# A change to a kernel

A Trainium2 kernel in raw Bass for eight cores. Each change is traced through the code before it is run; then its result is given, and at the end why.

## The inputs

From the reference program:

~~~python
kernel_name = 'mk_flamingo_gated_d1_seqx_r8_4e82dc'
~~~

The reference program's inputs, by name, type and shape, before any split over the cores:

~~~text
x: float32 [128, 64, 128]
ctx_1024: float32 [128, 64, 128]
mask_BxS2_bf1: bool [128, 64]
g_xattn: float32 [1]
g_ffn: float32 [1]
L0_xattn_gm: float32 [128]
L0_xattn_bm: float32 [128]
L0_xattn_gl: float32 [128]
L0_xattn_bl: float32 [128]
L0_xattn_Wq: float32 [128, 1024]
L0_xattn_Wk: float32 [128, 1024]
L0_xattn_Wv: float32 [128, 1024]
L0_xattn_Wo: float32 [1024, 128]
L0_ffn_U1: float32 [128, 32]
L0_ffn_V1: float32 [32, 512]
L0_ffn_b1: float32 [512]
L0_ffn_U2: float32 [512, 32]
L0_ffn_V2: float32 [32, 128]
L0_ffn_b2: float32 [128]
~~~

## The kernel

This version passes the check below. Parts that the changes do not touch are left out, as marked.

~~~python
from contextlib import ExitStack
import numpy as np
import concourse.bass as bass
from concourse import mybir
F32 = mybir.dt.float32
F32R = mybir.dt.float32r
BF16 = mybir.dt.bfloat16
U8 = mybir.dt.uint8
ALU = mybir.AluOpType
ACT = mybir.ActivationFunctionType
AX_X = mybir.AxisListType.X
NCORES = 8
P = 128
EPS = 1e-5
MASKED = 3.0e38
WARMING = 15
KEPT_WARM = 3
THIRDS = 3
FIRST = 1
GM, BM, GL, BL, G_XATTN, G_FFN, B1 = 0, 1, 2, 3, 4, 5, 6
GAMMA, BETA, B2 = 0, 1, 2
def flamingo_gated_block(
# ... lines 23 to 36 left out
):
    NG, _, GB, D = kv_in.shape
    NB = NG * GB
    F = mask.shape[0] // NB
    Q = P - F
    KV = F + Q
    NC = 2 * wqkT.shape[3]
    H = 2 * NC
    DH = P // 2
    R3, DFF = v1.shape
    FC, RANK = u2.shape[1:]
    GT = GB * Q
    TG = GT // P
    HB = NC // 2
    W2 = H * Q // 2
    SCALE = float(DH) ** -0.5
    N_COLS, N_ROWS = cols.shape[1], rows.shape[1]
    assert D == P and Q == DH and W2 == 512 and 2 * GT == 512 and FC == 4 and NG == 4 and TG == 2
    assert R3 == THIRDS * RANK and FC * RANK == P
    def wait(eng, sem, count):
        if count > 0:
            eng.wait_ge(sem, count)
    with ExitStack() as stack:
        def sb(name, shape, dt=F32):
            return stack.enter_context(nc.sbuf_tensor(name, shape, dt))
        def sem(name):
            return stack.enter_context(nc.semaphore(name))
# ... lines 64 to 82 left out
        u_lo = sb("u_lo", [P, 2, H, GB, Q], F32R)
        yT = sb("yT", [P, GT])
        v1_stack = sb("v1_stack", [R3, DFF], F32R)
        u1_sb = sb("u1_sb", [P, R3])
        u1_hi = sb("u1_hi", [P, R3], F32R)
        u1_lo = sb("u1_lo", [P, R3], F32R)
        u2_sb = sb("u2_sb", [P, FC, RANK])
        v2_sb = sb("v2_sb", [P, D])
        ident = sb("ident", [P, P])
# ... lines 92 to 111 left out
        rsum = sb("rsum", [P, 2, NC])
        v1_sb = w_qk[0:R3, 1, 0:FC, :].rearrange("p c d -> p (c d)")
        gelu = w_qk[:, :, :, :].rearrange("p a (c t) d -> p a c (t d)", c=FC)
        xhat = w_vo[:, 0, :, :]
        x1_b2 = w_vo[:, 1, :, :]
        pt_first = x1[:, :, :].rearrange("p t d -> p (t d)")
        fin = raw[:, 0:NB // 2, :]
        ones = tT[:, 1, 0, 0:4, :].rearrange("p h q -> p (h q)").bitcast(BF16)
        xT_hi = a_lo[:, 0:2 * TG, :].rearrange("p (e t) d -> p e (t d)", e=2)
        xT_lo = a_lo[:, 2 * TG:4 * TG, :].rearrange("p (e t) d -> p e (t d)", e=2)
        r_stack = a_lo[0:R3, 4 * TG:6 * TG, :].rearrange("p (e t) d -> p e (t d)", e=2)
        b_sum = (raw[:, NB // 2:NB // 2 + 4, :], raw[:, NB // 2 + 4:NB // 2 + 8, :], kv[:, 1, :, :], kvT[:, 0, :, :])
        u_last = tT[:, 0, :, :, :].rearrange("p b h q -> p (b h q)").rearrange("p (h b q) -> p h b q", h=H, b=GB)
        s_sb = kv[:, 0, :, :].rearrange("p (e t) d -> p e (t d)", e=2)
        r_mid, r_end = slice(RANK, 2 * RANK), slice(2 * RANK, R3)
        def of_unit(tile, n):
            return tile[:, 4 * n:4 * (n + 1), :]
        def tiles_of(i):
            first = TG * i if i < NG - 1 else TG * (NG - 1) + i - (NG - 1)
            return range(first, first + (TG if i < NG - 1 else 1))
        def in_pair(i):
            first = tiles_of(i)[0] % TG
            return min(i, NG - 1) % 2, slice(first, first + len(tiles_of(i)))
        def by_head(bank):
            return bank[:, :].rearrange("p (c d) -> p c d", d=D)
        bank = [stack.enter_context(nc.psum_tensor(f"bank{n}", [P, 512], F32)) for n in range(8)]
        sc_bank, tr_bank, u_bank, t_bank, y_bank = bank[0:2], bank[2:4], bank[4:6], bank[6], bank[7]
        FOLD_A = bank[0:4]
        T0_BANKS = [bank[n] for n in (4, 5, 6, 7)]
        T0_ON_ACT = (0, 2, 4, 5, 6)
        KVT_BANKS = [t_bank, tr_bank[0], y_bank, t_bank]
        FOLD_B = [bank[n] for n in (4, 5, 7, 5)]
        XT_BANKS = [t_bank, t_bank, t_bank, y_bank, y_bank]
        YN_BANKS = [t_bank, t_bank, y_bank]
        Y_LAST = bank[0:2]
        H_BANKS = [(bank[n], bank[n + 1]) for n in (2, 2, 2, 0)]
        s_bank = bank[4]
        O_BANKS = [bank[n] for n in (5, 5, 5, 5, 6)]
        raw_in = [sem(f"raw_in{n}") for n in range(3)]
        wqk_in = [sem(f"wqk_in{n}") for n in range(2)]
        wvo_in = sem("wvo_in")
        cols_in = sem("cols_in")
        rows_in = sem("rows_in")
        mask_in = sem("mask_in")
        ffn_w_in = sem("ffn_w_in")
        x_in_done = sem("x_in_done")
        ones_done = sem("ones_done")
        ident_zero = sem("ident_zero")
        ident_done = sem("ident_done")
        var_consts = sem("var_consts")
        gates_done = sem("gates_done")
# ... lines 163 to 204 left out
        y_last_done = sem("y_last_done")
        x1_done = sem("x1_done")
        x1_stats = sem("x1_stats")
        x1_mean_var = sem("x1_mean_var")
# ... lines 209 to 214 left out
        xT_hi_done = sem("xT_hi_done")
        xT_lo_done = sem("xT_lo_done")
        ffn_hi_done = sem("ffn_hi_done")
        ffn_lo_done = sem("ffn_lo_done")
        r_done = sem("r_done")
        r_hi_done = sem("r_hi_done")
        r_lo_done = sem("r_lo_done")
        h_done = sem("h_done")
        s_done = sem("s_done")
        s_out = sem("s_out")
        gelu_done = sem("gelu_done")
# ... lines 226 to 228 left out
        RAW_OF = (0, 1, 2, 2)
        block = stack.enter_context(nc.Block())
        @block.sync
        def _(sp):
            sp.dma_start(raw[:, 0:GB, :], kv_in[0]).then_inc(raw_in[0], 16)
            sp.dma_start(col[:, :], cols).then_inc(cols_in, 16)
            sp.dma_start(w_qk[:, :, NC // 2:NC, :], wqkT[1]).then_inc(wqk_in[1], 16)
            sp.dma_start(raw[:, GB:2 * GB, :], kv_in[1]).then_inc(raw_in[1], 16)
            for i, w in enumerate((wvT, wo)):
                sp.dma_start(w_vo[:, i, :, :], w).then_inc(wvo_in, 16)
            sp.dma_start(raw[:, 2 * GB:NB, :].rearrange("p (g b) d -> p g b d", b=GB),
                         kv_in[2:NG].rearrange("g p b d -> p g b d")).then_inc(raw_in[2], 16)
            sp.wait_ge(fold_a, 4)
            for dst, src in ((u1_sb[:, :], u1), (v1_sb, v1), (u2_sb[:, :, :], u2), (v2_sb[:, :], v2)):
                sp.dma_start(dst, src).then_inc(ffn_w_in, 16)
            sp.wait_ge(u_done, 2 * FIRST)
            sp.dma_start(x1[:, :, :], x_in).then_inc(x_in_done, 16)
            for i in range(NG + 1):
                tiles = slice(tiles_of(i)[0], tiles_of(i)[-1] + 1)
                sp.wait_ge(fin_done, i + 1)
                sp.dma_start(out[:, tiles, :], fin[:, tiles, :]).then_inc(stored, 16)
            sp.wait_ge(stored, 16 * (NG + 1))
        @block.tensor
        def _(pe):
            def split3(dst, w_hi, w_lo, m_hi, m_lo, first=True, last=True):
                pe.matmul(dst, w_hi, m_hi, start=first, stop=False)
                pe.matmul(dst, w_hi, m_lo, start=False, stop=False)
                return pe.matmul(dst, w_lo, m_hi, start=False, stop=last)
            def fold(dst, n, j, left, right):
                c, rows_of = 4 * (n // 2) + j, slice(DH * (n % 2), DH * (n % 2 + 1))
                return pe.matmul(dst[:, j * P:(j + 1) * P], left[rows_of, c, :], right[rows_of, c, :],
                                 start=True, stop=True)
# ... lines 261 to 273 left out
            def t_pair(dst, g, p):
                for n in range(2):
                    h = 2 * p + n
                    mm = split3(dst[:, n * GT:(n + 1) * GT], a_hi[:, h, :], a_lo[:, h, :],
                                latT_hi[:, g % 2, :, :].rearrange("p b q -> p (b q)"),
                                latT_lo[:, g % 2, :, :].rearrange("p b q -> p (b q)"))
                return mm
            def t_first(p):
                if p == 0:
                    pe.wait_ge(latT_lo_done, 1)
                if p % 2 == 0:
                    pe.wait_ge(a_lo_done, p // 2 + 1)
                if p == 2:
                    pe.wait_ge(kvT_out, 2)
                elif p >= 4:
                    pe.wait_ge(t0_out_act if p % 2 == 0 else t0_out_dve, (p - 4) // 2 + 1)
                t_pair(T0_BANKS[p % 4], 0, p).then_inc(t0_done, 1)
            def scores(s, h):
                g, k = s // GB, s % GB
                if g == 0:
                    if k == 0:
                        pe.wait_ge(t0_out_act, 2 if h == 0 else len(T0_ON_ACT))
                        pe.wait_ge(t0_out_dve, 2 if h == 0 else NC - len(T0_ON_ACT))
                elif k == 0 and h == 0:
                    pe.wait_ge(t_out, NC * g)
                wait(pe, exp_done, 2 * (s - 1) + h + 1)
                for n in range(HB):
                    c = HB * h + n
# ... lines 302 to 305 left out
            def t_beside(g, p):
                if p == 0:
                    pe.wait_ge(latT_lo_done, g + 1)
                    if g == 1:
                        pe.wait_ge(t0_out_act, len(T0_ON_ACT))
                    elif g == 2:
                        pe.wait_ge(t_out, NC)
                    else:
                        pe.wait_ge(kvT_out, 2 * g + 2)
                else:
                    pe.wait_ge(t_out, NC * (g - 1) + p)
                    if p == NC - 2:
                        wait(pe, x1_done, g - 2)
                t_pair(t_bank, g, p).then_inc(t_done, 1)
            def u_half(s, h):
                e, b = s // GB % 2, s % GB
                if s == 0 and h == 0:
                    pe.wait_ge(kv_done, 1)
                elif h == 0 and (s == FIRST or b == 0):
                    pe.wait_ge(kv_lo_done, s // GB + 1)
                pe.wait_ge(pT_lo_done, 2 * s + h + 1)
                if s == 0:
                    pe.wait_ge(b_lo_done, 4 if h else 1)
                wait(pe, u_lo_done if s <= NB - GB else u_hi_done, 2 * (s - 1) + h + 1)
                half = slice(h * W2, (h + 1) * W2)
                if s < FIRST:
                    mm = pe.matmul(u_bank[h][:, :], kv[:, 0, b, :], pt_first[:, half], start=True, stop=True)
                else:
                    mm = split3(u_bank[h][:, :], kv_hi[:, e, b, :], kv_lo[:, e, b, :], pt_hi[:, half], pt_lo[:, half])
                mm.then_inc(u_done, 1)
            def p_transposes(s, h):
                if s == 0 and h == 0:
                    pe.wait_ge(kvT_out, 4)
                wait(pe, pT_lo_done, 2 * (s - 1) + h + 1)
                pe.wait_ge(probs_done, 2 * s + h + 1)
                for n in range(HB):
                    mm = pe.transpose(tr_bank[h][:, n * P:(n + 1) * P], probs[:, s % 2, HB * h + n, :], ident[:, :])
                mm.then_inc(pT_done, 1)
            def y_quarter(g, c):
                if c == 0:
                    wait(pe, yT_out, g)
                    if g == 0:
                        pe.wait_ge(b_lo_done, 4)
                        pe.wait_ge(kvT_out, 6)
                pe.wait_ge(u_lo_done, 2 * GB * (g + 1) - (1 if c < 2 else 0))
                for h in range(H // 4 * c, H // 4 * (c + 1)):
                    mm = split3(y_bank[:, 0:GT], b_hi[:, h, :], b_lo[:, h, :],
                                u_hi[:, g % 2, h, :, :].rearrange("p b q -> p (b q)"),
                                u_lo[:, g % 2, h, :, :].rearrange("p b q -> p (b q)"),
# ... lines 355 to 357 left out
            def y_transposes(g):
                pe.wait_ge(yT_out, g + 1)
                if g == 0:
                    pe.wait_ge(t_out, NC * (g + 2) + 6)
                elif g == 1:
                    pe.wait_ge(xT_lo_done, 1)
                for t in range(TG):
                    mm = pe.transpose(YN_BANKS[g][:, t * P:(t + 1) * P], yT[:, t * P:(t + 1) * P], ident[:, :])
                mm.then_inc(y_nat, 1)
            def y_last(t, n):
                pe.wait_ge(u_hi_done, 2 * (NB - GB + 2 * (t + 1)) - 1 + n)
                if n == 0:
                    pe.wait_ge(exp_done, 2 * NB - 1 + t)
                    pe.wait_ge(b_sum_done, 4)
                for h in range(H // 2 * n, H // 2 * (n + 1)):
                    mm = pe.matmul(Y_LAST[t][:, 0:D],
                                   u_last[:, h, 2 * t:2 * t + 2, :].rearrange("p b q -> p (b q)"), b_sum[h // 4][:, h % 4, :],
                                   start=(h == 0), stop=(h == H - 1))
                if n == 1:
                    mm.then_inc(y_last_done, 1)
            def x_transposes(i):
                pe.wait_ge(xhat_done, i + 1)
                if i == 0:
                    pe.wait_ge(t_out, NC * (NG - 1))
                elif i < NG - 1:
                    pe.wait_ge(r_lo_done, i)
                elif i == NG:
                    pe.wait_ge(xT_lo_done, NG)
                for tile in tiles_of(i):
                    t = tile % TG
                    mm = pe.transpose(XT_BANKS[i][:, t * P:(t + 1) * P], xhat[:, tile, :], ident[:, :])
                mm.then_inc(xT_done, 1)
            def r_product(g):
                if g == 0:
                    pe.wait_ge(ffn_lo_done, 2)
                    pe.wait_ge(x1_done, 2)
                pe.wait_ge(xT_lo_done, g + 1 if g < NG - 1 else NG + 1)
                split3(XT_BANKS[g][0:R3, GT:2 * GT], u1_hi[:, :], u1_lo[:, :], xT_hi[:, g % 2, :],
                       xT_lo[:, g % 2, :]).then_inc(r_done, 1)
            def h_half(g, n):
                if n == 0:
                    pe.wait_ge(r_lo_done, g + 1)
                if g == 0:
                    pe.wait_ge(pT_lo_done, 2 * NB - 1 + n)
                elif g == 3:
                    pe.wait_ge(x1_done, NG + n)
                else:
                    pe.wait_ge(gelu_done, FC * (g - 1) + 2 * (n + 1))
                for i in range(2):
                    c = slice((2 * n + i) * P, (2 * n + i + 1) * P)
                    mm = pe.matmul(H_BANKS[g][n][:, i * GT:(i + 1) * GT], v1_stack[:, c], r_stack[:, g % 2, :],
                                   start=True, stop=True)
                mm.then_inc(h_done, 1)
            def s_product(g):
                pe.wait_ge(gelu_done, FC * (g + 1))
                if g == 0:
                    pe.wait_ge(u_hi_done, 2 * NB - 1)
                else:
                    pe.wait_ge(s_out, g)
                for c in range(FC):
                    mm = pe.matmul(s_bank[c * RANK:(c + 1) * RANK, 0:GT], u2_sb[:, c, :], gelu[:, g % 2, c, :],
                                   start=True, stop=True)
                mm.then_inc(s_done, 1)
            def ffn_out(i):
                pe.wait_ge(s_out, i + 1)
                if i == 0:
                    pe.wait_ge(u_hi_done, 2 * NB)
                elif i < NG:
                    pe.wait_ge(fin_done, i)
                for tile in tiles_of(i):
                    t = tile % TG
                    mm = pe.matmul(O_BANKS[i][:, t * P:(t + 1) * P], s_sb[:, in_pair(i)[0], t * P:(t + 1) * P],
                                   v2_sb[:, :], start=True, stop=True)
                mm.then_inc(o_done, 1)
            def b_fold(m):
                if m == 0:
                    pe.wait_ge(wvo_in, 32)
                    pe.wait_ge(t0_out_act, 4)
                else:
                    pe.wait_ge(b_lo_done, 2)
                    pe.wait_ge(t0_out_dve, NC - len(T0_ON_ACT))
                for j in range(4):
                    for n in (2 * m, 2 * m + 1):
                        mm = fold(FOLD_B[n], n, j, w_vo[:, 0, :, :], w_vo[:, 1, :, :])
                        if j == 3:
                            mm.then_inc(fold_b, 1)
            def a_fold(m):
                pe.wait_ge(wqk_in[m], 16)
                for j in range(4):
                    for n in (2 * m, 2 * m + 1):
                        mm = fold(FOLD_A[n], n, j, w_qk[:, 0, :, :], w_qk[:, 1, :, :])
                        if j == 3:
                            mm.then_inc(fold_a, 1)
            def keep_warm(n):
                for _ in range(n):
                    pe.matmul(y_bank[:, :], ones[:, 0:P], ones[:, :], start=True, stop=True)
            pe.wait_ge(ones_done, 1)
            keep_warm(18)
# ... lines 456 to 589 left out
            y_quarter(2, 1)
            r_product(0)
            u_half(12, 0)
            u_half(12, 1)
# ... lines 594 to 608 left out
            y_last(0, 1)
            r_product(1)
            y_transposes(2)
            u_half(15, 0)
            u_half(15, 1)
            h_half(0, 0)
            y_last(1, 0)
            h_half(0, 1)
            y_last(1, 1)
            h_half(1, 0)
            x_transposes(2)
            x_transposes(3)
            s_product(0)
            h_half(1, 1)
            r_product(2)
            x_transposes(4)
            ffn_out(0)
            r_product(3)
            h_half(2, 0)
            h_half(2, 1)
            s_product(1)
            h_half(3, 0)
            h_half(3, 1)
            ffn_out(1)
            s_product(2)
            s_product(3)
            ffn_out(2)
            ffn_out(3)
            ffn_out(4)
        @block.scalar
        def _(act):
            def kvT_rows(g):
                return KVT_BANKS[g][:, :].rearrange("p (b f) -> p b f", b=GB)
            def latents(g):
                e = g % 2
                wait(act, scores_done, 2 * GB * (g - 1))
                if g == 0:
                    act.wait_ge(cols_in, 16)
                act.wait_ge(kvT_done, g + 1)
                act.activation(latT_hi[:, e, :, :], kvT_rows(g)[:, :, F:KV], ACT.Identity, scale=col[:, GL:GL + 1],
                               bias=col[:, BL:BL + 1]).then_inc(latT_hi_done, 1)
                act.activation(kvT[:, e, :, F:KV], kvT_rows(g)[:, :, F:KV], ACT.Identity, scale=col[:, GL:GL + 1],
                               bias=col[:, BL:BL + 1]).then_inc(kvT_out, 1)
            def context(g):
                act.activation(kvT[:, g % 2, :, 0:F], kvT_rows(g)[:, :, 0:F], ACT.Identity, scale=col[:, GM:GM + 1],
                               bias=col[:, BM:BM + 1]).then_inc(kvT_out, 1)
            def a_hi_part(n):
                act.wait_ge(fold_a, n + 1)
                act.activation(of_unit(a_hi, n), by_head(FOLD_A[n]), ACT.Copy, scale=SCALE).then_inc(a_hi_done, 1)
            def t_to_sbuf(src, e, p):
                return act.activation(tT[:, e, :, 2 * p:2 * p + 2, :].rearrange("p b h q -> p h b q"),
                                      src[:, :].rearrange("p (h b q) -> p h b q", h=2, b=GB), ACT.Copy)
            def t_first(p):
                act.wait_ge(t0_done, p + 1)
                t_to_sbuf(T0_BANKS[p % 4], 0, p).then_inc(t0_out_act, 1)
            def t_beside(g, p):
                if p == 0:
                    wait(act, scores_done, 2 * GB * (g - 1))
                act.wait_ge(t_done, NC * (g - 1) + p + 1)
                t_to_sbuf(t_bank, g % 2, p).then_inc(t_out, 1)
            def exp_half(s, h):
                e = s % 2
                act.wait_ge(max_done, 2 * s + h + 1)
                wait(act, pT_done, 2 * (s - 2) + h + 1)
                for n in range(HB):
                    c = HB * h + n
                    mm = act.activation(probs[:, e, c, :], sc_bank[h][:, n * P:(n + 1) * P], ACT.Exp,
                                        bias=neg_max[:, e, c:c + 1], accum_out=sums[:, e, c:c + 1])
                mm.then_inc(exp_done, 1)
            def pt_hi_half(s, h):
                wait(act, u_done, 2 * (s - 1) + h + 1)
                act.wait_ge(pT_done, 2 * s + h + 1)
                act.activation(pt_hi[:, h * W2:(h + 1) * W2], tr_bank[h][:, :], ACT.Copy).then_inc(pT_hi_done, 1)
            def u_hi_half(s, h):
                if s == 2 * GB and h == 0:
                    act.wait_ge(y_done, 1)
                if s == NB - GB and h == 0:
                    act.wait_ge(scores_done, 2 * (NB - GB))
                act.wait_ge(u_done, 2 * s + h + 1)
                heads = slice(H // 2 * h, H // 2 * (h + 1))
                dst = u_hi[:, s // GB % 2, heads, s % GB, :] if s < NB - GB else u_last[:, heads, s % GB, :]
                act.activation(dst, u_bank[h][:, :].rearrange("p (h q) -> p h q", q=Q), ACT.Copy).then_inc(u_hi_done, 1)
            def y_to_sbuf(g):
                act.wait_ge(y_done, g + 1)
                wait(act, y_nat, g)
                act.activation(yT[:, :], y_bank[:, 0:GT], ACT.Copy).then_inc(yT_out, 1)
            def b_hi_part(n):
                act.wait_ge(fold_b, n + 1)
                act.activation(of_unit(b_hi, n), by_head(FOLD_B[n]), ACT.Copy).then_inc(b_hi_done, 1)
            def xT_hi_part(i):
                e, t = in_pair(i)
                cols_of = slice(t.start * P, t.stop * P)
                act.wait_ge(xT_done, i + 1)
                act.activation(xT_hi[:, e, cols_of], XT_BANKS[i][:, cols_of], ACT.Copy).then_inc(xT_hi_done, 1)
            def r_hi_part(g):
                act.wait_ge(r_done, g + 1)
                act.activation(r_stack[:, g % 2, :], XT_BANKS[g][0:R3, GT:2 * GT], ACT.Copy).then_inc(r_hi_done, 1)
            def load_exp_table():
                act.wait_ge(half_done, 1)
                act.activation(gelu_table[:, :], minus_half[:, 0:1], ACT.Tanh)
            def gates():
                act.wait_ge(cols_in, 16)
                act.activation(tanh_g[:, :], col[:, G_XATTN:G_FFN + 1], ACT.Tanh).then_inc(gates_done, 1)
            def load_gelu_table():
                act.activation(gelu_table[:, :], tanh_g[:, 0:1], ACT.Gelu_apprx_tanh)
            def gelu_chunk(g, c):
                if c % 2 == 0:
                    act.wait_ge(h_done, 2 * g + c // 2 + 1)
                if c == 0:
                    wait(act, s_done, g - 1)
                act.activation(gelu[:, g % 2, c, :], H_BANKS[g][c // 2][:, (c % 2) * GT:(c % 2 + 1) * GT],
                               ACT.Gelu_apprx_tanh, bias=col[:, B1 + c:B1 + c + 1]).then_inc(gelu_done, 1)
            act.dma_start(w_qk[:, :, 0:NC // 2, :], wqkT[0]).then_inc(wqk_in[0], 16)
            act.dma_start(mask_u8[:, :, :].rearrange("p b f -> p (b f)"),
                          mask.partition_broadcast(P)).then_inc(mask_in, 16)
            act.dma_start(row[:, :, :], rows).then_inc(rows_in, 16)
            load_exp_table()
            a_hi_part(0)
            latents(0)
            a_hi_part(1)
            a_hi_part(2)
            gates()
            a_hi_part(3)
            context(0)
            t_first(0)
            t_first(2)
# ... lines 735 to 853 left out
            pt_hi_half(13, 1)
            r_hi_part(0)
            u_hi_half(12, 0)
            u_hi_half(12, 1)
# ... lines 858 to 869 left out
            u_hi_half(15, 0)
            r_hi_part(1)
            u_hi_half(15, 1)
            load_gelu_table()
            gelu_chunk(0, 0)
            gelu_chunk(0, 1)
            gelu_chunk(0, 2)
            gelu_chunk(0, 3)
            gelu_chunk(1, 0)
            xT_hi_part(2)
            xT_hi_part(3)
            gelu_chunk(1, 1)
            gelu_chunk(1, 2)
            r_hi_part(2)
            xT_hi_part(4)
            gelu_chunk(1, 3)
            r_hi_part(3)
            gelu_chunk(2, 0)
            gelu_chunk(2, 1)
            gelu_chunk(2, 2)
            gelu_chunk(2, 3)
            gelu_chunk(3, 0)
            gelu_chunk(3, 1)
            gelu_chunk(3, 2)
            gelu_chunk(3, 3)
        @block.vector
        def _(dve):
            def statistics(g):
                dve.wait_ge(raw_in[RAW_OF[g]], 16)
                for b in range(GB):
                    mm = dve.bn_stats(kv_st[:, g % 2, b, :], raw[:, GB * g + b, :])
                mm.then_inc(ln_stats, 1)
            def mean_var(g):
                dve.wait_ge(ln_stats, g + 1)
                for b in range(GB):
                    mm = dve.bn_aggr(kv_mv[:, g % 2, b, :], kv_st[:, g % 2, b, :])
                mm.then_inc(ln_mean_var, 1)
            def variance(g):
                dve.wait_ge(ln_mean_var, g + 1)
                dve.tensor_scalar(kv_w[:, g % 2, :], kv_mv[:, g % 2, :, 1], var_mul[:, 0:1], var_add[:, 0:1],
                                  ALU.mult, ALU.add).then_inc(ln_var, 1)
            def standardise(g):
                e = g % 2
                dve.wait_ge(ln_rstd, g + 1)
                for b in range(GB):
                    mm = dve.tensor_scalar(raw[:, GB * g + b, :], raw[:, GB * g + b, :], kv_mv[:, e, b, 0:1],
                                           kv_r[:, e, b:b + 1], ALU.subtract, ALU.mult)
                mm.then_inc(z_done, 1)
            def lat_lo(g):
                dve.wait_ge(kvT_out, 2 * g + 1)
                dve.tensor_tensor(latT_lo[:, g % 2, :, :], kvT[:, g % 2, :, F:KV], latT_hi[:, g % 2, :, :].bitcast(F32),
                                  ALU.subtract).then_inc(latT_lo_done, 1)
            def a_lo_part(n):
                dve.wait_ge(a_hi_done, n + 1)
                dve.scalar_tensor_tensor(of_unit(a_lo, n), by_head(FOLD_A[n]), SCALE, of_unit(a_hi, n).bitcast(F32),
                                         ALU.mult, ALU.subtract).then_inc(a_lo_done, 1)
            def b_lo_part(n):
                dve.wait_ge(b_hi_done, n + 1)
                dve.tensor_tensor(of_unit(b_lo, n), by_head(FOLD_B[n]), of_unit(b_hi, n).bitcast(F32),
                                  ALU.subtract).then_inc(b_lo_done, 1)
            def t_first(p):
                dve.wait_ge(t0_done, p + 1)
                dve.tensor_copy(tT[:, 0, :, 2 * p:2 * p + 2, :].rearrange("p b h q -> p h b q"),
                                T0_BANKS[p % 4][:, :].rearrange("p (h b q) -> p h b q", h=2, b=GB)
                                ).then_inc(t0_out_dve, 1)
            def mask_half(s, h):
                if s == 0:
                    dve.wait_ge(mask_done, 1)
                dve.wait_ge(scores_done, 2 * s + h + 1)
                v = sc_bank[h][:, :].rearrange("p (n f) -> p n f", n=HB)[:, :, 0:F]
                dve.tensor_tensor(v, v, mask_add[:, s, :].unsqueeze(1).to_broadcast([P, HB, F]),
                                  ALU.add).then_inc(masked, 1)
            def max_half(s, h):
                dve.wait_ge(masked, 2 * s + h + 1)
                dve.tensor_reduce(neg_max[:, s % 2, HB * h:HB * (h + 1)],
                                  sc_bank[h][:, :].rearrange("p (n f) -> p n f", n=HB), AX_X, ALU.max,
                                  negate=True).then_inc(max_done, 1)
            def rsum_half(s, h):
                dve.wait_ge(exp_done, 2 * s + h + 1)
                half = slice(HB * h, HB * (h + 1))
                dve.reciprocal(rsum[:, s % 2, half], sums[:, s % 2, half]).then_inc(rsum_done, 1)
            def pt_half(s, h):
                wait(dve, u_done, 2 * (s - 1) + h + 1)
                dve.wait_ge(pT_done, 2 * s + h + 1)
                dve.tensor_copy(pt_first[:, h * W2:(h + 1) * W2], tr_bank[h][:, :]).then_inc(pT_lo_done, 1)
            def pt_lo_half(s, h):
                half = slice(h * W2, (h + 1) * W2)
                dve.wait_ge(pT_hi_done, 2 * (s - FIRST) + h + 1)
                dve.tensor_tensor(pt_lo[:, half], tr_bank[h][:, :], pt_hi[:, half].bitcast(F32),
                                  ALU.subtract).then_inc(pT_lo_done, 1)
            def u_lo_half(s, h):
                e, b, heads = s // GB % 2, s % GB, slice(H // 2 * h, H // 2 * (h + 1))
                dve.wait_ge(u_hi_done, 2 * s + h + 1)
                dve.tensor_tensor(u_lo[:, e, heads, b, :], u_bank[h][:, :].rearrange("p (h q) -> p h q", q=Q),
                                  u_hi[:, e, heads, b, :].bitcast(F32), ALU.subtract).then_inc(u_lo_done, 1)
            def add_attention(i):
                tiles = slice(tiles_of(i)[0], tiles_of(i)[-1] + 1)
                if i < NG - 1:
                    dve.wait_ge(y_nat, i + 1)
                    y = YN_BANKS[i][:, 0:GT]
                else:
                    dve.wait_ge(y_last_done, i - (NG - 1) + 1)
                    y = Y_LAST[i - (NG - 1)][:, 0:D]
                if i == 0:
                    dve.wait_ge(x_in_done, 16)
                    dve.wait_ge(gates_done, 1)
                dve.scalar_tensor_tensor(x1[:, tiles, :], y.rearrange("p (t d) -> p t d", d=D), tanh_g[:, 0:1],
                                         x1[:, tiles, :], ALU.mult, ALU.add).then_inc(x1_done, 1)
            def x1_statistics(i):
                dve.wait_ge(x1_done, i + 1)
                for tile in tiles_of(i):
                    mm = dve.bn_stats(x1_st[:, in_pair(i)[0], tile % TG, :], x1[:, tile, :])
                mm.then_inc(x1_stats, 1)
            def x1_mean(i):
                dve.wait_ge(x1_stats, i + 1)
                for tile in tiles_of(i):
                    e = in_pair(i)[0]
                    mm = dve.bn_aggr(x1_mv[:, e, tile % TG, :], x1_st[:, e, tile % TG, :])
                mm.then_inc(x1_mean_var, 1)
            def x1_variance(i):
                e, t = in_pair(i)
                dve.wait_ge(x1_mean_var, i + 1)
                dve.tensor_scalar(x1_w[:, e, t], x1_mv[:, e, t, 1], EPS, None, ALU.add).then_inc(x1_var, 1)
            def x1_normalised(i):
                dve.wait_ge(x1_rstd, i + 1)
                for tile in tiles_of(i):
                    e, t = in_pair(i)[0], tile % TG
                    mm = dve.tensor_scalar(xhat[:, tile, :], x1[:, tile, :], x1_mv[:, e, t, 0:1],
                                           x1_r[:, e, t:t + 1], ALU.subtract, ALU.mult)
                mm.then_inc(xhat_done, 1)
            def xT_lo_part(i):
                e, t = in_pair(i)
                cols_of = slice(t.start * P, t.stop * P)
                dve.wait_ge(xT_hi_done, i + 1)
                dve.tensor_tensor(xT_lo[:, e, cols_of], XT_BANKS[i][:, cols_of], xT_hi[:, e, cols_of].bitcast(F32),
                                  ALU.subtract).then_inc(xT_lo_done, 1)
            def ffn_lo():
                dve.wait_ge(ffn_hi_done, 1)
                dve.tensor_tensor(u1_lo[:, :], u1_sb[:, :], u1_hi[:, :].bitcast(F32),
                                   ALU.subtract).then_inc(ffn_lo_done, 1)
                dve.tensor_tensor(v1_stack[r_end, :], v1_sb[r_end, :], v1_stack[r_end, :].bitcast(F32),
                                   ALU.subtract).then_inc(ffn_lo_done, 1)
            def r_lo_part(g):
                dve.wait_ge(r_hi_done, g + 1)
                dve.tensor_tensor(r_stack[r_mid, g % 2, :], XT_BANKS[g][r_mid, GT:2 * GT],
                                  r_stack[r_mid, g % 2, :].bitcast(F32), ALU.subtract).then_inc(r_lo_done, 1)
            def s_to_sbuf(i):
                e, t = in_pair(i)
                cols_of = slice(t.start * P, t.stop * P)
                dve.wait_ge(s_done, min(i, NG - 1) + 1)
                wait(dve, o_done, min(i, NG - 1) - 1)
                dve.tensor_copy(s_sb[:, e, cols_of], s_bank[:, cols_of]).then_inc(s_out, 1)
            def finish(i):
                t = in_pair(i)[1]
                tiles = slice(tiles_of(i)[0], tiles_of(i)[-1] + 1)
                dve.wait_ge(o_done, i + 1)
                dve.wait_ge(x1_b2_done, min(i, NG - 1) + 1)
                o = O_BANKS[i][:, t.start * P:t.stop * P]
                dve.scalar_tensor_tensor(fin[:, tiles, :], o.rearrange("p (t d) -> p t d", d=D), tanh_g[:, 1:2],
                                         x1_b2[:, tiles, :], ALU.mult, ALU.add).then_inc(fin_done, 1)
            dve.memset(ones[:, :], 1.0).then_inc(ones_done, 1)
            dve.memset(var_mul[0:F, :], 1.0)
            dve.memset(var_mul[F:P, :], 1.0 + EPS)
            dve.memset(var_add[0:F, :], EPS)
            dve.memset(var_add[F:P, :], EPS * EPS).then_inc(var_consts, 1)
            dve.wait_ge(var_consts, 1)
            statistics(0)
# ... lines 1037 to 1222 left out
            pt_lo_half(13, 1)
            r_lo_part(0)
            rsum_half(15, 0)
            x1_normalised(1)
# ... lines 1227 to 1237 left out
            x1_mean(3)
            r_lo_part(1)
            x1_variance(2)
            x1_variance(3)
            x1_normalised(2)
            x1_normalised(3)
            add_attention(4)
            x1_statistics(4)
            x1_mean(4)
            x1_variance(4)
            xT_lo_part(2)
            xT_lo_part(3)
            x1_normalised(4)
            s_to_sbuf(0)
            xT_lo_part(4)
            r_lo_part(2)
            finish(0)
            r_lo_part(3)
            s_to_sbuf(1)
            finish(1)
            s_to_sbuf(2)
            s_to_sbuf(3)
            s_to_sbuf(4)
            finish(2)
            finish(3)
            finish(4)
        @block.gpsimd
        def _(pool):
            def norm_half(s, h):
                pool.wait_ge(rsum_done, 2 * s + h + 1)
                v = probs[:, s % 2, HB * h:HB * (h + 1), :]
                pool.tensor_tensor(v, v, rsum[:, s % 2, HB * h:HB * (h + 1)].unsqueeze(2).to_broadcast([P, HB, KV]),
                                   ALU.mult).then_inc(probs_done, 1)
            def scale_rows(g):
                if g == 0:
                    pool.wait_ge(rows_in, 16)
                pool.wait_ge(z_done, g + 1)
                if g == 2:
                    pool.wait_ge(u_done, 2 * FIRST)
                if g >= 2:
                    pool.wait_ge(kv_lo_done, g - 1)
                pool.tensor_tensor(kv[:, g % 2, :, :], raw[:, GB * g:GB * (g + 1), :],
                                   row[:, GAMMA:GAMMA + 1, :].to_broadcast([P, GB, D]), ALU.mult).then_inc(kv_scaled, 1)
            def shift_rows(g):
                pool.wait_ge(kv_scaled, g + 1)
                pool.tensor_tensor(kv[:, g % 2, :, :], kv[:, g % 2, :, :],
                                   row[:, BETA:BETA + 1, :].to_broadcast([P, GB, D]), ALU.add).then_inc(kv_done, 1)
            def rows_hi(g):
                pool.wait_ge(kv_done, g + 1)
                wait(pool, u_done, 2 * GB * (g - 1))
                pool.tensor_copy(kv_hi[:, g % 2, :, :], kv[:, g % 2, :, :]).then_inc(kv_hi_done, 1)
            def rows_lo(g):
                pool.wait_ge(kv_hi_done, g + 1)
                pool.tensor_tensor(kv_lo[:, g % 2, :, :], kv[:, g % 2, :, :], kv_hi[:, g % 2, :, :].bitcast(F32),
                                   ALU.subtract).then_inc(kv_lo_done, 1)
            def x1_with_b2(g):
                tiles = slice(TG * g, TG * (g + 1))
                if g == 0:
                    pool.wait_ge(b2_done, 1)
                pool.wait_ge(x1_done, g + 1 if g < NG - 1 else NG + 1)
                pool.tensor_tensor(x1_b2[:, tiles, :], x1[:, tiles, :],
                                   b2_gated[:, :].unsqueeze(1).to_broadcast([P, TG, D]), ALU.add).then_inc(x1_b2_done, 1)
            def rstd(g):
                if g == 0:
                    pool.wait_ge(half_done, 1)
                pool.wait_ge(ln_var, g + 1)
                pool.tensor_tensor(kv_r[:, g % 2, :], kv_w[:, g % 2, :], minus_half[:, :], ALU.pow).then_inc(ln_rstd, 1)
            def mask_rows():
                pool.wait_ge(mask_in, 16)
                pool.tensor_scalar(mask_add[:, :, :].rearrange("p b f -> p (b f)"),
                                   mask_u8[:, :, :].rearrange("p b f -> p (b f)"), -1.0, MASKED, ALU.add,
                                   ALU.mult).then_inc(mask_done, 1)
            def b2_gate():
                pool.wait_ge(gates_done, 1)
                pool.wait_ge(rows_in, 16)
                pool.tensor_scalar(b2_gated[:, :], row[:, B2, :], tanh_g[:, 1:2], None, ALU.mult).then_inc(b2_done, 1)
            def ffn_hi():
                pool.wait_ge(ffn_w_in, 64)
                pool.tensor_copy(u1_hi[:, :], u1_sb[:, :])
                pool.tensor_copy(v1_stack[:, :], v1_sb).then_inc(ffn_hi_done, 1)
            def x1_scale(i):
                e, t = in_pair(i)
                pool.wait_ge(x1_var, i + 1)
                pool.tensor_tensor(x1_r[:, e, t], x1_w[:, e, t], minus_half[:, t], ALU.pow).then_inc(x1_rstd, 1)
            def b_sum_part(n):
                heads = slice(4 * n, 4 * (n + 1))
                if n == 0:
                    pool.wait_ge(kvT_done, NG)
                    pool.wait_ge(kv_scaled, NG)
                    pool.wait_ge(b_lo_done, 4)
                elif n == 2:
                    pool.wait_ge(kv_lo_done, NG)
                elif n == 3:
                    pool.wait_ge(scores_done, 2 * (NB - GB))
                pool.tensor_tensor(b_sum[n], b_hi[:, heads, :].bitcast(F32), b_lo[:, heads, :].bitcast(F32),
                                   ALU.add).then_inc(b_sum_done, 1)
# ... lines 1334 to 1406 left out
def kernel(x, ctx_1024, mask_BxS2_bf1, g_xattn, g_ffn, L0_xattn_gm, L0_xattn_bm, L0_xattn_gl, L0_xattn_bl,
# ... lines 1408 to 1412 left out
    B, Q, D = x.shape
    F = ctx.shape[1]
    NB = B // NCORES
    def by_pair_of_heads(w):
        return np.ascontiguousarray(np.asarray(w).reshape(-1, 2, 4, P // 2, D).transpose(1, 3, 0, 2, 4).reshape(P, -1, D))
    def in_halves(*ws):
        return np.ascontiguousarray(np.stack([by_pair_of_heads(w).reshape(P, 2, -1, D) for w in ws]).transpose(2, 1, 0, 3, 4))
    def down(v, n=P):
        return np.broadcast_to(np.asarray(v).reshape(1, -1), (n, np.asarray(v).size))
# ... lines 1422 to 1426 left out
    shared = {
# ... lines 1428 to 1430 left out
        "u1": np.tile(u1, (1, THIRDS)), "v1": np.tile(np.asarray(L0_ffn_V1), (THIRDS, 1)),
        "u2": np.ascontiguousarray(u2.reshape(-1, P, u2.shape[1]).transpose(1, 0, 2)),
        "v2": np.tile(np.asarray(L0_ffn_V2), (u2.shape[0] // P, 1)),
# ... lines 1434 to 1445 left out
    args = [nc.dram_tensor(n, maps[0][n].shape, mybir.dt.from_np(maps[0][n].dtype), kind="ExternalInput").ap()
            for n in names]
    out = nc.dram_tensor("out", maps[0]["x_in"].shape, F32, kind="ExternalOutput").ap()
# ... lines 1449 to 1452 left out
~~~

## The check

Each version is built for the chip and then run in the instruction-level simulator with its race detector on. The run must end, and the outputs must be finite and agree with the reference within bounds. A version can fail by a data race, a semaphore race, a deadlock, NaN or inf, wrong values, a read of memory that it has not written, or a refusal by the build. The simulator fills memory that was never written with NaN and refuses most reads of bytes that still belong to an earlier tile. The race detector takes semaphore waits and drains, with what follows from them, as order. Queue order serves between TensorE's matmuls and transposes, except in the row-tile case below; on another engine it does not order a compute instruction's write after an earlier compute instruction's read, whatever the distance. It also counts as data races, when nothing orders them, two engines on one PSUM bank and 32-partition quadrant, reads included; two matmuls from different row tiles of one tiling mode into one bank and quadrant; and two Pool instructions in which different Q7 cores both read or both write the same 16 partitions, the cores being counted from each operand's start partition. A wait on an engine's compute instruction covers its earlier compute instructions. Most reads of SBUF or PSUM bytes last written under another tensor's name are refused, padding included.

## Change 1, to the kernel above

~~~diff
--- before.py
+++ after.py
@@ -132,6 +132,15 @@
         def in_pair(i):
             first = tiles_of(i)[0] % TG
             return min(i, NG - 1) % 2, slice(first, first + len(tiles_of(i)))
+        def cols_of(i):
+            t = in_pair(i)[1]
+            return slice(t.start * P, t.stop * P)
+        def r_cols(i):
+            return slice(GT + cols_of(i).start, GT + cols_of(i).stop)
+        def h_cols(i, c):
+            n = c % 2 if i < NG - 1 else c
+            width = len(tiles_of(i)) * P
+            return slice(n * width, (n + 1) * width)
         def by_head(bank):
             return bank[:, :].rearrange("p (c d) -> p c d", d=D)
         bank = [stack.enter_context(nc.psum_tensor(f"bank{n}", [P, 512], F32)) for n in range(8)]
@@ -141,10 +150,10 @@
         T0_ON_ACT = (0, 2, 4, 5, 6)
         KVT_BANKS = [t_bank, tr_bank[0], y_bank, t_bank]
         FOLD_B = [bank[n] for n in (4, 5, 7, 5)]
-        XT_BANKS = [t_bank, t_bank, t_bank, y_bank, y_bank]
+        XT_BANKS = [t_bank, t_bank, t_bank, y_bank, t_bank]
         YN_BANKS = [t_bank, t_bank, y_bank]
         Y_LAST = bank[0:2]
-        H_BANKS = [(bank[n], bank[n + 1]) for n in (2, 2, 2, 0)]
+        H_BANKS = [(bank[2], bank[3])] * 3 + [(bank[0],) * 2, (bank[1],) * 2]
         s_bank = bank[4]
         O_BANKS = [bank[n] for n in (5, 5, 5, 5, 6)]
         raw_in = [sem(f"raw_in{n}") for n in range(3)]
@@ -382,41 +391,41 @@
                 elif i < NG - 1:
                     pe.wait_ge(r_lo_done, i)
                 elif i == NG:
-                    pe.wait_ge(xT_lo_done, NG)
+                    pe.wait_ge(r_lo_done, NG - 1)
                 for tile in tiles_of(i):
                     t = tile % TG
                     mm = pe.transpose(XT_BANKS[i][:, t * P:(t + 1) * P], xhat[:, tile, :], ident[:, :])
                 mm.then_inc(xT_done, 1)
-            def r_product(g):
-                if g == 0:
+            def r_product(i):
+                if i == 0:
                     pe.wait_ge(ffn_lo_done, 2)
                     pe.wait_ge(x1_done, 2)
-                pe.wait_ge(xT_lo_done, g + 1 if g < NG - 1 else NG + 1)
-                split3(XT_BANKS[g][0:R3, GT:2 * GT], u1_hi[:, :], u1_lo[:, :], xT_hi[:, g % 2, :],
-                       xT_lo[:, g % 2, :]).then_inc(r_done, 1)
-            def h_half(g, n):
+                e, part = in_pair(i)[0], cols_of(i)
+                pe.wait_ge(xT_lo_done, i + 1)
+                split3(XT_BANKS[i][0:R3, r_cols(i)], u1_hi[:, :], u1_lo[:, :], xT_hi[:, e, part],
+                       xT_lo[:, e, part]).then_inc(r_done, 1)
+            def h_half(i, n):
                 if n == 0:
-                    pe.wait_ge(r_lo_done, g + 1)
-                if g == 0:
+                    pe.wait_ge(r_lo_done, i + 1)
+                if i == 0:
                     pe.wait_ge(pT_lo_done, 2 * NB - 1 + n)
-                elif g == 3:
-                    pe.wait_ge(x1_done, NG + n)
+                elif i < NG - 1:
+                    pe.wait_ge(gelu_done, FC * (i - 1) + 2 * (n + 1))
                 else:
-                    pe.wait_ge(gelu_done, FC * (g - 1) + 2 * (n + 1))
-                for i in range(2):
-                    c = slice((2 * n + i) * P, (2 * n + i + 1) * P)
-                    mm = pe.matmul(H_BANKS[g][n][:, i * GT:(i + 1) * GT], v1_stack[:, c], r_stack[:, g % 2, :],
-                                   start=True, stop=True)
+                    pe.wait_ge(x1_done, i + 1)
+                for c in (2 * n, 2 * n + 1):
+                    mm = pe.matmul(H_BANKS[i][n][:, h_cols(i, c)], v1_stack[:, c * P:(c + 1) * P],
+                                   r_stack[:, in_pair(i)[0], cols_of(i)], start=True, stop=True)
                 mm.then_inc(h_done, 1)
-            def s_product(g):
-                pe.wait_ge(gelu_done, FC * (g + 1))
-                if g == 0:
+            def s_product(i):
+                pe.wait_ge(gelu_done, FC * (i + 1))
+                if i == 0:
                     pe.wait_ge(u_hi_done, 2 * NB - 1)
                 else:
-                    pe.wait_ge(s_out, g)
+                    pe.wait_ge(s_out, i)
                 for c in range(FC):
-                    mm = pe.matmul(s_bank[c * RANK:(c + 1) * RANK, 0:GT], u2_sb[:, c, :], gelu[:, g % 2, c, :],
-                                   start=True, stop=True)
+                    mm = pe.matmul(s_bank[c * RANK:(c + 1) * RANK, cols_of(i)], u2_sb[:, c, :],
+                                   gelu[:, in_pair(i)[0], c, cols_of(i)], start=True, stop=True)
                 mm.then_inc(s_done, 1)
             def ffn_out(i):
                 pe.wait_ge(s_out, i + 1)
@@ -625,15 +634,19 @@
             ffn_out(0)
             r_product(3)
             h_half(2, 0)
+            r_product(4)
             h_half(2, 1)
             s_product(1)
             h_half(3, 0)
             h_half(3, 1)
             ffn_out(1)
             s_product(2)
+            h_half(4, 0)
+            h_half(4, 1)
             s_product(3)
             ffn_out(2)
             ffn_out(3)
+            s_product(4)
             ffn_out(4)
         @block.scalar
         def _(act):
@@ -696,13 +709,13 @@
                 act.wait_ge(fold_b, n + 1)
                 act.activation(of_unit(b_hi, n), by_head(FOLD_B[n]), ACT.Copy).then_inc(b_hi_done, 1)
             def xT_hi_part(i):
-                e, t = in_pair(i)
-                cols_of = slice(t.start * P, t.stop * P)
+                e = in_pair(i)[0]
                 act.wait_ge(xT_done, i + 1)
-                act.activation(xT_hi[:, e, cols_of], XT_BANKS[i][:, cols_of], ACT.Copy).then_inc(xT_hi_done, 1)
-            def r_hi_part(g):
-                act.wait_ge(r_done, g + 1)
-                act.activation(r_stack[:, g % 2, :], XT_BANKS[g][0:R3, GT:2 * GT], ACT.Copy).then_inc(r_hi_done, 1)
+                act.activation(xT_hi[:, e, cols_of(i)], XT_BANKS[i][:, cols_of(i)], ACT.Copy).then_inc(xT_hi_done, 1)
+            def r_hi_part(i):
+                act.wait_ge(r_done, i + 1)
+                act.activation(r_stack[:, in_pair(i)[0], cols_of(i)], XT_BANKS[i][0:R3, r_cols(i)],
+                               ACT.Copy).then_inc(r_hi_done, 1)
             def load_exp_table():
                 act.wait_ge(half_done, 1)
                 act.activation(gelu_table[:, :], minus_half[:, 0:1], ACT.Tanh)
@@ -711,12 +724,14 @@
                 act.activation(tanh_g[:, :], col[:, G_XATTN:G_FFN + 1], ACT.Tanh).then_inc(gates_done, 1)
             def load_gelu_table():
                 act.activation(gelu_table[:, :], tanh_g[:, 0:1], ACT.Gelu_apprx_tanh)
-            def gelu_chunk(g, c):
-                if c % 2 == 0:
-                    act.wait_ge(h_done, 2 * g + c // 2 + 1)
+            def gelu_chunk(i, c):
+                if i < NG - 1 and c % 2 == 0:
+                    act.wait_ge(h_done, 2 * i + c // 2 + 1)
+                elif c == 0:
+                    act.wait_ge(h_done, 2 * i + 2)
                 if c == 0:
-                    wait(act, s_done, g - 1)
-                act.activation(gelu[:, g % 2, c, :], H_BANKS[g][c // 2][:, (c % 2) * GT:(c % 2 + 1) * GT],
+                    wait(act, s_done, min(i, NG - 1) - 1)
+                act.activation(gelu[:, in_pair(i)[0], c, cols_of(i)], H_BANKS[i][c // 2][:, h_cols(i, c)],
                                ACT.Gelu_apprx_tanh, bias=col[:, B1 + c:B1 + c + 1]).then_inc(gelu_done, 1)
             act.dma_start(w_qk[:, :, 0:NC // 2, :], wqkT[0]).then_inc(wqk_in[0], 16)
             act.dma_start(mask_u8[:, :, :].rearrange("p b f -> p (b f)"),
@@ -886,12 +901,17 @@
             r_hi_part(3)
             gelu_chunk(2, 0)
             gelu_chunk(2, 1)
+            r_hi_part(4)
             gelu_chunk(2, 2)
             gelu_chunk(2, 3)
             gelu_chunk(3, 0)
             gelu_chunk(3, 1)
             gelu_chunk(3, 2)
             gelu_chunk(3, 3)
+            gelu_chunk(4, 0)
+            gelu_chunk(4, 1)
+            gelu_chunk(4, 2)
+            gelu_chunk(4, 3)
         @block.vector
         def _(dve):
             def statistics(g):
@@ -998,10 +1018,9 @@
                                            x1_r[:, e, t:t + 1], ALU.subtract, ALU.mult)
                 mm.then_inc(xhat_done, 1)
             def xT_lo_part(i):
-                e, t = in_pair(i)
-                cols_of = slice(t.start * P, t.stop * P)
+                e, part = in_pair(i)[0], cols_of(i)
                 dve.wait_ge(xT_hi_done, i + 1)
-                dve.tensor_tensor(xT_lo[:, e, cols_of], XT_BANKS[i][:, cols_of], xT_hi[:, e, cols_of].bitcast(F32),
+                dve.tensor_tensor(xT_lo[:, e, part], XT_BANKS[i][:, part], xT_hi[:, e, part].bitcast(F32),
                                   ALU.subtract).then_inc(xT_lo_done, 1)
             def ffn_lo():
                 dve.wait_ge(ffn_hi_done, 1)
@@ -1009,16 +1028,15 @@
                                    ALU.subtract).then_inc(ffn_lo_done, 1)
                 dve.tensor_tensor(v1_stack[r_end, :], v1_sb[r_end, :], v1_stack[r_end, :].bitcast(F32),
                                    ALU.subtract).then_inc(ffn_lo_done, 1)
-            def r_lo_part(g):
-                dve.wait_ge(r_hi_done, g + 1)
-                dve.tensor_tensor(r_stack[r_mid, g % 2, :], XT_BANKS[g][r_mid, GT:2 * GT],
-                                  r_stack[r_mid, g % 2, :].bitcast(F32), ALU.subtract).then_inc(r_lo_done, 1)
+            def r_lo_part(i):
+                e, part = in_pair(i)[0], cols_of(i)
+                dve.wait_ge(r_hi_done, i + 1)
+                dve.tensor_tensor(r_stack[r_mid, e, part], XT_BANKS[i][r_mid, r_cols(i)],
+                                  r_stack[r_mid, e, part].bitcast(F32), ALU.subtract).then_inc(r_lo_done, 1)
             def s_to_sbuf(i):
-                e, t = in_pair(i)
-                cols_of = slice(t.start * P, t.stop * P)
-                dve.wait_ge(s_done, min(i, NG - 1) + 1)
+                dve.wait_ge(s_done, i + 1)
                 wait(dve, o_done, min(i, NG - 1) - 1)
-                dve.tensor_copy(s_sb[:, e, cols_of], s_bank[:, cols_of]).then_inc(s_out, 1)
+                dve.tensor_copy(s_sb[:, in_pair(i)[0], cols_of(i)], s_bank[:, cols_of(i)]).then_inc(s_out, 1)
             def finish(i):
                 t = in_pair(i)[1]
                 tiles = slice(tiles_of(i)[0], tiles_of(i)[-1] + 1)
@@ -1253,13 +1271,14 @@
             r_lo_part(2)
             finish(0)
             r_lo_part(3)
+            r_lo_part(4)
             s_to_sbuf(1)
             finish(1)
             s_to_sbuf(2)
             s_to_sbuf(3)
-            s_to_sbuf(4)
             finish(2)
             finish(3)
+            s_to_sbuf(4)
             finish(4)
         @block.gpsimd
         def _(pool):
~~~

### Trace

1. The diff in order.
- Helpers `cols_of(i)`, `r_cols(i)`, `h_cols(i, c)` are added beside `in_pair`.
- `XT_BANKS[4]` moves from `y_bank` (bank 7) to `t_bank` (bank 6). `H_BANKS` becomes five pairs: (2,3) three times, then (0,0), (1,1).
- PE helpers: `x_transposes(4)` now waits on `r_lo_done` at 3 instead of `xT_lo_done` at 4. `r_product`, `h_half` and `s_product` are indexed by unit, 0 to 4.
- PE order: `r_product(4)`, `h_half(4, 0)`, `h_half(4, 1)`, `s_product(4)` are added.
- ACT: `xT_hi_part`, `r_hi_part`, `gelu_chunk` use the new columns. `r_hi_part(4)` and `gelu_chunk(4, 0..3)` are added.
- DVE: `xT_lo_part`, `r_lo_part`, `s_to_sbuf` use the new columns. `r_lo_part(4)` is added and `s_to_sbuf(4)` moves after `finish(3)`.

2. Helper values. NG=4, TG=2, GT=256. `tiles_of` gives 0:{0,1}, 1:{2,3}, 2:{4,5}, 3:{6}, 4:{7}. `in_pair(3)` = (1, 0:1) and `in_pair(4)` = (1, 1:2). So `cols_of` is 0:256 for units 0 to 2, 0:128 for 3, 128:256 for 4. `r_cols` is 256:512, then 256:384 and 384:512. `h_cols(0, 3)` is 256:512; `h_cols(3, c)` is c*128:(c+1)*128, the last 384:512. All end inside a 512-column bank. Every printed local variable `cols_of` is replaced, so no printed function shadows the helper and then calls it.

3. `XT_BANKS[4] = t_bank`. Bank 6 is then shared by unit 2 (transposes in columns 0:256, r in 256:512) and unit 4 (transposes in 128:256, r in 384:512). Question: what keeps `x_transposes(4)` off bank 6 while unit 2 is still being read? The line is
`pe.wait_ge(r_lo_done, NG - 1)`, that is, `r_lo_done >= 3`. The last reader of unit 2 in that bank is `r_lo_part(2)`, which increments `r_lo_done` to 3. As protection for the data, the wait covers both the transposed columns and r.

4. Can that wait be met? `r_lo_done` is incremented only by `...ALU.subtract).then_inc(r_lo_done, 1)` in `r_lo_part`. Printed calls on the DVE queue are `r_lo_part(0)`, `r_lo_part(1)`, then `r_lo_part(2)`, `(3)`, `(4)`. The count is therefore 2 before `r_lo_part(2)` and 3 after it.

5. The DVE order around it is
`xT_lo_part(2)`, `xT_lo_part(3)`, `x1_normalised(4)`, `s_to_sbuf(0)`, `xT_lo_part(4)`, `r_lo_part(2)`, `finish(0)`, `r_lo_part(3)`.
The last hunk begins at `r_lo_part(2)`, and both adjacent hunk headers have the same line offset (18), so nothing between them moved. `xT_lo_part(4)` still stands directly in front of `r_lo_part(2)`.

6. What `xT_lo_part(4)` needs: `dve.wait_ge(xT_hi_done, i + 1)` with i=4, that is 5. On ACT, `xT_hi_part(4)` gives the fifth increment after `act.wait_ge(xT_done, 5)`. The fifth `xT_done` comes from the final transpose in `x_transposes(4)`. In that function the transposes stand behind the wait for `r_lo_done >= 3`.
The chain is:
- PE at `x_transposes(4)` waits for the third `r_lo_done`, from `r_lo_part(2)`.
- DVE cannot reach `r_lo_part(2)` until `xT_lo_part(4)` has passed its wait on `xT_hi_done` at 5.
- ACT at `xT_hi_part(4)` waits for `xT_done` at 5, from PE.
This is a cycle through three engines.

7. Can any engine step around it? The wait instructions sit in each engine's in-order stream, and the Trainium skill's PSUM page says the ScalarE and VectorE queues are strict FIFO. PE may pull only weight loads ahead, and matmuls start in program order; a transpose is a matmul. None of the three can leave the cycle. A sixth increment source is not printed. Unit counts leave no room for one: `h_half(0, 0)` takes `r_lo_done >= 1` and `x_transposes(2)` takes 2, one per `r_lo_part`.

8. Correctness of the comparison with the old wait. The old line was `pe.wait_ge(xT_lo_done, NG)`, met by `xT_lo_part(3)`, which precedes `xT_lo_part(4)` on DVE. The old form had no cycle. The wait that remained for unit 2's r, `r_lo_done >= 3`, was used only in `h_half(2, 0)`, which follows `x_transposes(4)` on PE.

9. Is the stall point reached, or is something else met first? PE up to there: `x_transposes(2)` waits `r_lo_done >= 2`; `x_transposes(3)` writes bank 7; `s_product(0)` waits `gelu_done >= 4`; `h_half(1, 1)` waits `gelu_done >= 4` and writes bank 3; `r_product(2)` waits `xT_lo_done >= 3`. For units 0 to 2 these operands are identical to the earlier ones: `cols_of` is 0:256, `r_cols` 256:512, `h_cols` the same two halves, banks (2,3). `gelu_chunk(0..1, c)` keeps its waits, because `i < NG - 1 and c % 2 == 0` is taken for c=0 and 2; for c=1 or 3 the `elif c == 0` is false. `s_to_sbuf(0)` waits `s_done >= 1`, as before. Nothing before the stall is a new access.

10. Remaining places, which lie past the stall.
- `r_product(3)` writes bank 7, columns 256:384, after `xT_lo_done >= 4`; `r_product(4)` writes bank 6, columns 384:512, after `xT_lo_done >= 5`. `xT_lo_done >= 4` does order it behind `xT_lo_part(3)`'s read of bank 7.
- `h_half(3, n)` waits `x1_done >= 4`, the add that read bank 0; `h_half(4, n)` waits 5, the one that read bank 1.
- `gelu_chunk(3, 0)` waits `h_done >= 8`, so all of bank 0 is written before ACT reads; unit 4 waits 10.
- `gelu_chunk(4, c)` writes columns 128:256 of slot 1. Its `s_done` wait is `min(4, 3) - 1` = 2, which covers unit 1's reads of that slot.
- `s_product(4)` waits `gelu_done >= 20` and `s_out >= 4`. `s_to_sbuf(4)` waits `s_done >= 5`.
- `ffn_out(4)` writes bank 6 after `s_out >= 5`, a chain that runs through `r_lo_part(4)`, the last reader of that bank.
These close, yet none is reached.

11. Weighing. The cycle of steps 5 and 6 depends on no timing: it holds on every schedule, since each edge is a fixed wait or the fixed order of one engine. No new race, wrong operand or build rule appears ahead of it; the added operands stay in known buffers, within bounds. The forecast is that the run stops with PE at `x_transposes(4)`, ACT at `xT_hi_part(4)` and DVE at `xT_lo_part(4)`.

Verdict before the run: it deadlocks (chance of passing: 2 in 100).

### Result

The version deadlocked.

~~~text
DeadlockException: Deadlock detected!
simulate(): machine quiescent with 12 timeline(s) still parked — deadlock:
  Core 0: ACT waits for PE, PE waits for DVE, DVE waits for ACT.
  Core 0: ACT is stuck at I-1725 (Activation, kernel.py:714): xT_done (Sem167) is 4 and must be >= 5. PE I-1171 (Matmult, kernel.py:397) would add 1, but PE is stuck at it.
  Core 0: PE is stuck at I-1171 (Matmult, kernel.py:397): r_lo_done (Sem174) is 2 and must be >= 3. DVE I-2243 (TensorTensor, kernel.py:1034) would add 1, but comes 1 instruction after I-2241, where DVE is stuck; 2 more instructions would add to it.
  Core 0: DVE is stuck at I-2241 (TensorTensor, kernel.py:1023): xT_hi_done (Sem168) is 4 and must be >= 5. ACT I-1725 (Activation, kernel.py:714) would add 1, but ACT is stuck at it.
  Core 0: PL is stuck at I-2443 (EventSemaphore, just after kerne
~~~

## Trying a fix

Step 6 found this cycle: PE holds at r_lo_done 2 of 3 (I-1171), DVE at xT_hi_done 4 of 5 (I-2241), ACT at xT_done 4 of 5. The message's PL line is cut. A repair must put `r_lo_part(2)` before `xT_lo_part(4)`; bank 6 needs PE's wait.

~~~diff
--- before.py
+++ after.py
@@ -1268,6 +1268,6 @@
             x1_normalised(4)
             s_to_sbuf(0)
+            r_lo_part(2)
             xT_lo_part(4)
-            r_lo_part(2)
             finish(0)
             r_lo_part(3)
~~~

`r_lo_part(2)` now needs only `r_product(2)` and `r_hi_part(2)`, both ahead of unit 4's transposes in their queues, so `r_lo_done` reaches 3. No count changes. The risk is the newly reached tail: banks 0, 1, 4 and 6, and the split slots. Recounting its waits through `h_done` 10, `gelu_done` 20, `s_out` 5 and `o_done` 5 finds no cycle or unordered access; the left-out lines leave a small doubt. Chance of passing: 93 in 100.

The patched version passed the check.

The pass confirms that the swap breaks the ring and that the tail runs clean; the patched version was not run on a chip. It cures the fault and keeps the change whole, though unit 4's transposes stay behind unit 2's r. "must put" is too strong: a free bank in `XT_BANKS[4]`, with its own wait, would do. "needs only" is false: `r_lo_part(2)` also stands behind `s_to_sbuf(0)`, which waits for `s_done`. "both ahead of unit 4's transposes in their queues" holds for `r_product(2)`; on ACT, `r_hi_part(2)` is ahead of `xT_hi_part(4)`.

## Why change 1 failed

The rule comes from the code: each engine passes its waits in program order, so a wait can be met only if its increment does not stand behind something that needs, directly or through other engines, what the waiting engine does after that wait. Before the change `xT_lo_done` at `NG` was enough, since unit 4 used `y_bank` and `xT_lo_part(3)` came ahead of `xT_lo_part(4)`.

A chip would hang too (not run): the waits are real instructions, and the Trainium skill's hang page names unsatisfiable semaphore waits as a cause.

The trace in hindsight. The forecast was right, and by the right cause. One false step. Step 5 says "both adjacent hunk headers have the same line offset (18)": the header `-1009,16 +1028,15` starts at offset 19 and reaches 18 only after its net loss of one line, while `-1253,13 +1271,14` starts at 18. Its conclusion, that nothing between them moved, still holds. Step 4's count of 2 leaned partly on a DVE listing with gaps; the message confirms 2. The closures in step 10 lay past the stall; the patched version keeps those lines, reaches them and passes, which supports them.

To carry over. When a change gives a call a new wait or a new count, find the call that gives the required count and read what stands before it on its own queue; if that call or an earlier one there needs, directly or through other engines, what the waiting engine does only after the wait, the wait can never be met.
